# A change to a kernel

A Trainium2 kernel in raw Bass. Each change is traced through the code before it is run; then its result is given, and at the end why.

## The inputs

The reference program's inputs, by name, type and shape:

~~~text
x: float32 [8, 512, 512]
ctx_512: float32 [8, 64, 128]
L0_xattn_Wq: float32 [512, 512]
L0_xattn_Wkv_expand: float32 [1024, 128]
L0_xattn_Wout: float32 [512, 512]
L0_ffn_router_w: float32 [8, 512]
L0_ffn_wg: float32 [8, 512, 256]
L0_ffn_wu: float32 [8, 512, 256]
L0_ffn_wd: float32 [8, 256, 512]
L0_ffn_sg_w: float32 [512, 256]
L0_ffn_sg_b: float32 [256]
L0_ffn_su_w: float32 [512, 256]
L0_ffn_su_b: float32 [256]
L0_ffn_sd_w: float32 [256, 512]
L0_ffn_sd_b: float32 [512]
~~~

## The kernel

This version passes the check below. Parts that the changes do not touch are left out, as marked.

~~~python
import concourse.bass as bass
from concourse import mybir
from contextlib import ExitStack
F32 = mybir.dt.float32
F16 = mybir.dt.float16
I32 = mybir.dt.int32
U32 = mybir.dt.uint32
ALU = mybir.AluOpType
ACT = mybir.ActivationFunctionType
AX = mybir.AxisListType
P = 128
B, S, H = 8, 512, 512
NH, HD = 16, 32
SK, L = 64, 128
E, I = 8, 256
C = H // P
CI = I // P
PAIRS = NH // 2
HPC = P // HD
TPB = S // P
T = B * S // P
TOKENS = T * P
SLOTS = 2 * T + E - 1
VW = HD + 1
ROW = H + E
Y_RING = 4
ADD_BEHIND = 6
# ... lines 28 to 36 stand in the diff
GU = C * 2 * I
WE = GU + CI * H
PIECE = 512
PIECES = WE // PIECE
W_UP = 2.0 ** 14
X_UP = 2.0 ** 11
# ... lines 43 to 46 left out
M_CTX, M_WK, M_WV, M_WQ, M_WO, M_GU, M_DOWN, M_BIAS, M_R = range(9)
N_MAG = 9
MAGS = N_MAG - M_WO
(S_K, S_V, S_EXP, S_X1, S_GU, S_HID, S_BASE, S_R, S_TMP, S_TMP2) = range(10)
N_SC = 10
def xattn_moe(nc, x, ctxT, wqT, wkT, wvT, woT, routerT, experts, shared, sh_b, sd_b, out):
# ... lines 53 to 56 left out
    with stack:
        def sb(name, shape, dt=F32):
            return stack.enter_context(nc.sbuf_tensor(name, shape, dt))
        def sem(name):
            return stack.enter_context(nc.semaphore(name))
# ... lines 62 to 70 left out
        ctx_sb, wk_sb, wv_sb, wq_raw, wo_raw, sh_raw, r_raw = staged
        ctx_sb = ctx_sb.rearrange("p (b d k) -> p b d k", b=B, d=2)
        w_sh = sb("w_sh", [P, 2, WE], F16)
        w_q = sb("w_q", [P, 2, C * H], F16)
        w_o = sb("w_o", [P, 2, C * H], F16)
        w_r = sb("w_r", [P, 2, C * E], F16)
# ... lines 77 to 81 left out
        k_bd = k_bd.rearrange("p (v c h k) -> p v c h k", v=2, c=C, h=HPC)
        v_bd = v_bd.rearrange("p (v r h w) -> p v r h w", v=2, r=PAIRS, h=2)
        bd_flat = kv_store[:, sum(sizes[:2]):]
# ... lines 85 to 91 stand in the diff
        mag_max = sb("mag_max", [MAGS, 2])
        mag_diag = sb("mag_diag", [MAGS, 2, MAGS])
        ones_rows = sb("ones_rows", [MAGS, P])
        pow2 = sb("pow2", [P, N_MAG])
        inv2 = sb("inv2", [P, N_MAG])
        sc = sb("sc", [P, N_SC])
# ... lines 98 to 106 left out
        probs = sb("probs", [P, NH, SK])
        probsT = sb("probsT", [P, 2, PAIRS, P], F16)
        attn = sb("attn", [P, NH, HD])
        attnT = sb("attnT", [P, 2, C, P], F16)
        xy = sb("xy", [P, 2, H])
# ... lines 112 to 117 stand in the diff
        tabs = sb("tabs", [P, 4 * SLOTS])
        piece = sb("piece", [P, PIECE])
# ... lines 120 to 163 left out
        GATE_BANK, UP_BANK, DOWN_BANK, XG_BANK, RANK_BANK, HOT_BANK = (5, 7), (2, 3), (0, 1), (4, 6), 4, 6
# ... lines 165 to 167 left out
        y_w = sb("y_w", [P, 2, 1])
        y_w_terms = sb("y_w_terms", [P, E])
        psum = stack.enter_context(nc.psum_tensor("psum", [P, 8, 512], F32))
        def bank(n, k=1):
            return psum[:, n:n + k, :].rearrange("p n w -> p (n w)")
        def flat(t4):
            return t4.rearrange("p c q -> p (c q)")
        waits_met = sem("waits_met")
        ctx_in, wq_in, wo_in, wsh_in, bias_in = [sem(n) for n in ("ctx_in", "wq_in", "wo_in", "wsh_in", "bias_in")]
# ... lines 177 to 184 stand in the diff
            sem(n) for n in ("expert_in", "e_mags", "e_mags_stored", "e_mags_back", "e_chain", "e_scales_ready",
                             "piece_hi", "piece_split")]
        xa_loaded = [sem(f"xa_loaded{i}") for i in range(2)]
        xr_loaded = [sem(f"xr_loaded{i}") for i in range(2)]
        ln_chain = [sem("ln1_chain"), sem("ln2_chain")]
        ln_var = [sem("ln1_var"), sem("ln2_var")]
        ln_eps = [sem("ln1_eps"), sem("ln2_eps")]
        ln_pow = [sem("ln1_pow"), sem("ln2_pow")]
# ... lines 193 to 200 stand in the diff
            "attnT_mm", "attnT_hi", "attnT_ready", "proj_mm", "x1_ready", "x1b_ready")]
        xn2_ready, xn2T_mm, xn2T_hi, xn2T_ready, xT_stored, router_mm, logits_ready, logits_stored, base_stored = [
            sem(n) for n in ("xn2_ready", "xn2T_mm", "xn2T_hi", "xn2T_ready", "xT_stored", "router_mm",
                             "logits_ready", "logits_stored", "base_stored")]
        xn2_stored = [sem(f"xn2_stored{i}") for i in range(2)]
        route_const, route_chain, both_ready, rank_mm = [sem(n) for n in (
            "route_const", "route_chain", "both_ready", "rank_mm")]
        hot_ready, hot_used = sem("hot_ready"), sem("hot_used")
        gather_ready, add_ready, experts_ready, tables_ready = [sem(n) for n in (
            "gather_ready", "add_ready", "experts_ready", "tables_ready")]
        adds_ready, add_turn = sem("adds_ready"), sem("add_turn")
        y_added = [sem(f"y_added{i}") for i in range(2)]
        gathered = [sem(f"gathered{i}") for i in range(4)]
        shared_in = [sem(f"shared_in{i}") for i in range(4)]
        base_back = [sem(f"base_back{i}") for i in range(Y_RING)]
        y_stored = [sem(f"y_stored{i}") for i in range(Y_RING)]
# ... lines 217 to 224 stand in the diff
            if not isinstance(value, int) or value > 0:
                eng.wait_ge(semaphore, value)
        def plain(eng):
            eng.sem_inc(waits_met, 1)
# ... lines 229 to 244 left out
        def elive(n):
            return 0 <= n < ENTRIES
# ... lines 247 to 264 left out
        def _(sp):
# ... lines 266 to 280 left out
            def step(b, j):
                tile = TPB * b + j
                t3, t5, t6 = tile - 3, tile - 5, tile - 6
# ... lines 284 to 287 left out
                if live(t5):
                    sp.wait_ge(x1b_ready, t5 + 1)
                    sp.dma_start(out[bass.ds(t5 * P, P), :], base).then_inc(base_stored, 16)
                if live(t6):
                    sp.wait_ge(logits_ready, t6 + 1)
                    sp.dma_start(xn_dram[bass.ds(t6 * P, P), H:ROW],
# ... lines 294 to 301 stand in the diff
                if j == 0 and e is not None:
                    sp.wait_ge(expert_in, 16 * e)
                    load_expert(e)
                if live(t5):
                    sp.wait_ge(xn2_ready, t5 + 1)
                    sp.dma_start(xn_dram[bass.ds(t5 * P, P), 0:H], xn2[:, (j + 1) % 2, 0:H]
                                 ).then_inc(xn2_stored[(j + 1) % 2], 16)
                    sp.wait_ge(xn2T_ready, t5 + 1)
# ... lines 310 to 313 left out
            def load_shared(n):
                if n >= 4:
                    sp.wait_ge(up_mm, n - 3)
                else:
                    sp.wait_ge((q_mm, scores_mm, av_mm, av_mm)[n], T)
# ... lines 319 to 321 left out
            def load_base(n):
                if n >= Y_RING:
                    sp.wait_ge(y_stored[n % Y_RING], 16 * (n // Y_RING))
                sp.wait_ge(base_stored, 16 * (n + 1))
                sp.dma_start(y[:, n % Y_RING, :], out[n * P:(n + 1) * P, :]).then_inc(base_back[n % Y_RING], 16)
            def store_shared(n):
                sp.wait_ge(y_ready, n + 1)
                sp.dma_start(out[n * P:(n + 1) * P, :], y[:, n % Y_RING, :]).then_inc(y_stored[n % Y_RING], 16)
            def entry(n):
                if 0 <= n - 3 < T:
                    store_shared(n - 3)
# ... lines 333 to 343 left out
            sp.dma_start(wo_raw, woT).then_inc(wo_in, 16)
# ... lines 345 to 372 left out
            for t in range(3, SLOTS):
                before_t = sp.value_load(adds_before[0:1, t - 1:t], min_val=16, max_val=16 * SLOTS)
                sp.wait_ge(y_added[(t - 1) % 2], before_t)
                sp.sem_inc(add_turn, 1)
# ... lines 377 to 393 stand in the diff
            def inv_std(which, tile):
                pool.wait_ge(ln_var[which], tile + 1)
                wait(pool, (xn1_ready, xn2_ready)[which], tile)
                plain(pool)
                pool.tensor_scalar(rstd[:, which, 0:1], moments[:, which, 1:2], EPS, None, ALU.add).then_inc(ln_eps[which], 1)
# ... lines 399 to 405 left out
            def low_piece(e, k):
                pool.wait_ge(piece_hi, 2 * (e * PIECES + k + 1))
# ... lines 408 to 413 stand in the diff
                    plain(pool)
                    pool.tensor_copy(k_bd[rows, :, :, h, :], k_all[rows, :, :, bass.ds(b * SK, SK)]).then_inc(k_bd_ready, 1)
                    pool.wait_ge(k_bd_ready, HPC * b + h + 1)
            def batch_values(b):
                for h in range(2):
                    rows = slice(SK * h, SK * h + SK)
                    plain(pool)
                    pool.tensor_copy(v_bd[rows, :, :, h, 0:HD],
                                     v_all[rows, :, bass.ds(b, 1), :, :].rearrange("p v o r d -> p v (o r) d")
                                     ).then_inc(v_bd_ready, 1)
# ... lines 424 to 430 stand in the diff
                if j == 3 and live(t3):
                    wait(pool, av_mm, t3)
                    if isinstance(t3, int) and t3 == 0:
                        pool.wait_ge(v_split, 4)
                    pool.wait_ge(ln_rstd[0], tile + 1)
# ... lines 436 to 441 stand in the diff
                        pool.wait_ge(k_split, 1)
# ... lines 443 to 448 stand in the diff
                    pool.wait_ge(x1_ready, t4 + 1)
                    wait(pool, base_stored, 16 * t4)
                    if isinstance(t4, int) and t4 == 0:
                        pool.wait_ge(bias_in, 32)
# ... lines 453 to 458 stand in the diff
            with pool.Fori(2, B) as b:
                for j in range(TPB):
# ... lines 461 to 466 stand in the diff
            pool.memset(tri, 1.0).then_inc(route_const, 1)
            pool.memset(ones_pp, 1.0).then_inc(route_const, 1)
            pool.wait_ge(route_const, 1)
            pool.affine_select(out=tri, in_=tri, compare_op=ALU.is_ge, fill=0.0, base=-1,
# ... lines 471 to 475 left out
            iota(steps128.rearrange("p (e t) -> p e t", **te), [[0, E], [P, T]], 0, 0)
            iota(iota_p16, [[1, P]], 0, 0)
            iota(iota_s, [[1, SLOTS]], 0, 0)
            iota(iota_s16, [[1, SLOTS]], 0, 0)
# ... lines 480 to 485 stand in the diff
            pool.wait_ge(logits_stored, 16 * T)
            def gather(t):
                wait(pool, y_w_ready, t - 3)
                pool.indirect_dma_start(x_in[:, t % 4, :], None, xn_dram,
                                        bass.IndirectOffsetOnAxis(gather_at[:, t:t + 1], 0)
                                        ).then_inc(gathered[t % 4], 16)
            def add(t):
                pool.wait_ge(y_ready, T + t + 1)
                wait(pool, y_added[t % 2], 16 * (t // 2))
                if t in (1, 2):
                    pool.wait_ge(y_added[(t - 1) % 2], 16 * ((t + 1) // 2))
                wait(pool, add_turn, t - 2)
                pool.indirect_dma_start(out, bass.IndirectOffsetOnAxis(add_at[:, t:t + 1], 0),
                                        y[:, t % Y_RING, :], None, bounds_check=TOKENS - 1, oob_is_err=False,
                                        compute_op=ALU.add).then_inc(y_added[t % 2], 16)
# ... lines 501 to 506 stand in the diff
                        pool.wait_ge(y_stored[i], 16 * T // Y_RING)
                if t >= ADD_BEHIND:
                    add(t - ADD_BEHIND)
            for i in range(2):
                pool.wait_ge(y_added[i], 16 * ((SLOTS + 1 - i) // 2))
        @block.scalar
        def _(act):
            def copy(dst, src, scale, done):
                act.activation(dst, src, ACT.Copy, scale=scale).then_inc(done, 1)
            def first_weights():
                act.wait_ge(scales_ready, 1)
# ... lines 518 to 520 left out
                for b in (0, 4):
                    act.wait_ge(v_mm, b + 4)
                    for h in range(2):
                        copy(*value_parts(0, b, h), sc[SK * h:SK * h + SK, S_V:S_V + 1], v_hi)
            def more_weights():
# ... lines 526 to 535 stand in the diff
                act.wait_ge(e_scales_ready, e + 1)
                wait(act, piece_split, e * PIECES + k)
                plain(act)
                copy(split_piece(e, 0, k), raw_piece(e, k), esc_now, piece_hi)
                copy(piece[:, :], raw_piece(e, k), esc_now, piece_hi)
            def step(b, j):
                tile = TPB * b + j
                t1, t2, t3, t4, t5, t6 = [tile - n for n in range(1, 7)]
# ... lines 544 to 552 left out
                if live(t2):
                    act.wait_ge(q_mm, t2 + 1)
                    copy(flat(qT[:, 0, :, :]), bank(5), Q_DOWN, qT_hi)
                if live(t4):
                    act.wait_ge(attnT_mm, t4 + 1)
                    copy(flat(attnT[:, 0, :, :]), bank(4), 1.0, attnT_hi)
                if live(t3):
                    for n in range(2):
                        act.wait_ge(probsT_mm, 2 * t3 + n + 1)
                        copy(probsT_flat[:, 4 * P * n:4 * P * n + 4 * P], bank(n), P_UP, probsT_hi)
                if live(t5):
                    act.wait_ge(xn2T_mm, t5 + 1)
                    wait(act, xT_stored, 16 * t5)
                    copy(flat(xn2T[:, 0, :, :]), bank(6), X_UP, xn2T_hi)
# ... lines 567 to 574 stand in the diff
                                   scale=rstd[:, 0, 1:2]).then_inc(xn1_ready, 1)
                if pieces:
                    high_piece(e, pieces[0])
                entry_amid(tile, entry)
                if live(t2):
                    act.wait_ge(shifted, t2 + 1)
                    act.activation(probs[:, :, :], probs[:, :, :], ACT.Exp, scale=sc[:, S_EXP:S_EXP + 1]).then_inc(probs_ready, 1)
# ... lines 582 to 585 left out
            def entry(n):
                m, k = n - 1, n - 2
                t, tm, tk = ranked(n), ranked(m), ranked(k)
# ... lines 589 to 595 left out
                if elive(m):
                    wait(act, hid_ready, m)
                    if tm is None:
# ... lines 599 to 604 left out
                        wait(act, down_mm, m - 1)
                        copy(flat(hidT[:, m % 2, 0, :, :]), hid[:, :], sc[:, S_HID:S_HID + 1], hidT_hi)
                    else:
                        if tm == 0:
                            act.wait_ge(tables_ready, 1)
# ... lines 610 to 615 stand in the diff
            links = [0]
            def link(ins):
# ... lines 618 to 620 left out
            def magnitude(col, src):
                dve.tensor_reduce(mags[:, col:col + 1], src, AX.X, ALU.max, apply_absolute_value=True).then_inc(mags_ready, 1)
# ... lines 623 to 634 left out
            def col(table, n):
                return table[:, n:n + 1]
            def low(dst, src, scale, high, done):
                dve.scalar_tensor_tensor(dst, src, scale, high, ALU.mult, ALU.subtract).then_inc(done, 1)
            def first_weights():
# ... lines 640 to 655 left out
                for n, b in enumerate((0, 4)):
                    for h in range(2):
                        dve.wait_ge(v_hi, 2 * n + h + 1)
                        dst, src = value_parts(1, b, h)
# ... lines 660 to 663 left out
            def more_scales():
# ... lines 665 to 685 left out
                link(dve.tensor_scalar(inv_g, inv_g, col(sc, S_GU), None, ALU.mult))
                link(dve.tensor_scalar(sh_bias[:, CI:2 * CI], sh_bias[:, CI:2 * CI], col(inv2, M_GU), X_UP * W_UP,
                                       ALU.mult, ALU.mult))
# ... lines 689 to 703 stand in the diff
                dve.wait_ge(ln_chain[which], tile + 1)
                plain(dve)
                dve.bn_aggr(moments[:, which, :], stats[:, which, :]).then_inc(ln_var[which], 1)
            def expert_magnitudes(e, n):
                if n == 0:
                    dve.wait_ge(expert_in, 16 * (e + 1))
                    wait(dve, e_mags_stored, 16 * e)
                start, size = ((0, GU // 2), (GU // 2, GU // 2), (GU, WE - GU))[n]
# ... lines 712 to 714 left out
            def expert_scales(e):
# ... lines 716 to 728 left out
                after(dve.tensor_scalar(i2.bitcast(I32), p2.bitcast(I32), -1.0, float(0x7F000000), ALU.mult, ALU.add))
                dve.tensor_scalar(esc[:, bass.ds(e, 1), :].rearrange("p o n -> p (o n)"), i2, W_UP, None, ALU.mult
# ... lines 731 to 737 stand in the diff
                    stage_stats(0, x_in[:, j % 2, 0:H], tile)
                if e is not None and j in ((1, 2, 3) if isinstance(b, int) and b == 0 else (0, 2, 3)):
                    expert_magnitudes(e, max(0, j - 1))
# ... lines 741 to 748 stand in the diff
                                      ALU.subtract).then_inc(attnT_ready, 1)
                if live(t3):
                    for n in range(2):
# ... lines 752 to 760 stand in the diff
                entry_amid(tile, entry)
                if live(t2):
# ... lines 763 to 773 stand in the diff
                                      ALU.subtract).then_inc(shifted, 1)
                if live(t4):
                    dve.wait_ge(proj_mm, t4 + 1)
                    dve.wait_ge(xr_loaded[j % 2], 16 * (TPB // 2 * b + j // 2 - 1))
                    wait(dve, x1b_ready, t4)
                    wait(dve, xn2_ready, t4)
                    dve.scalar_tensor_tensor(x1, bank(4), col(sc, S_X1), x_in[:, 2 + j % 2, 0:H], ALU.mult,
                                             ALU.add).then_inc(x1_ready, 1)
                    dve.wait_ge(x1_ready, t4 + 1)
                    stage_stats(1, x1, t4)
                if live(t3):
                    dve.wait_ge(av_mm, t3 + 1)
                    av = psum[:, 0:2, 0:4 * 2 * VW].rearrange("p n (q w) -> p n q w", w=VW)
                    dve.reciprocal(recip[:, :].rearrange("p (n q) -> p n q", n=2), av[:, :, :, HD]).then_inc(recip_ready, 1)
                    dve.wait_ge(recip_ready, t3 + 1)
                    wait(dve, attnT_mm, t3)
                    dve.tensor_tensor(attn[:, :, :].rearrange("p (n q) d -> p n q d", n=2), av[:, :, :, 0:HD],
                                      recip[:, :].rearrange("p (n q) -> p n q", n=2)[:, :, :, None].to_broadcast(
                                          [P, 2, NH // 2, HD]), ALU.mult).then_inc(attn_ready, 1)
                if j == 0 and found(b - 1) is not None:
                    expert_scales(b - 1)
                if isinstance(b, int) and (b, j) == (0, 0):
# ... lines 796 to 803 stand in the diff
                ins.then_inc(route_chain, 1)
# ... lines 805 to 935 left out
            def entry(n):
                m, k = n - 1, n - 2
                t, tm, tk = ranked(n), ranked(m), ranked(k)
                if tk is not None:
                    dve.wait_ge(hidT_hi, k + 1)
                    dve.tensor_tensor(flat(hidT[:, k % 2, 1, :, :]), psum[:, HT_BANK[k % 2], 0:I],
                                      flat(hidT[:, k % 2, 0, :, :]), ALU.subtract).then_inc(hidT_ready, 1)
# ... lines 943 to 945 left out
                if tm is not None:
                    if tm == 0:
                        dve.wait_ge(tables_ready, 1)
                    dve.wait_ge(gathered[tm % 4], 16 * (tm // 4 + 1))
                    wait(dve, y_w_ready, tm)
# ... lines 951 to 957 stand in the diff
                    dve.wait_ge(up_mm, m + 1)
                    if tm is None:
                        wait(dve, hidT_ready, m)
# ... lines 961 to 967 left out
                        low(flat(hidT[:, m % 2, 1, :, :]), hid[:, :], col(sc, S_HID), flat(hidT[:, m % 2, 0, :, :]), hidT_ready)
                    else:
                        if tm == 0:
                            dve.wait_ge(hidT_ready, m)
# ... lines 972 to 990 stand in the diff
        @block.tensor
        def _(pe):
            def transposes(dst, src, n, done):
                for c in range(n):
                    last = pe.transpose(dst[:, c * P:(c + 1) * P], src[:, c * P:(c + 1) * P], ident[:, :])
                last.then_inc(done, 1)
            PASSES = ((0, 0), (0, 1), (1, 0))
            def product(dst, lhsT, rhs, n, done=None):
                for c in range(n):
                    for a, z in PASSES:
                        last = pe.matmul(dst, lhsT(a, c), rhs(z, c), start=(c == 0 and a == z == 0),
# ... lines 1002 to 1018 left out
            def first_products():
                pe.wait_ge(ctx_in, 4 * 16)
                for c in range(C):
                    last = pe.matmul(psum[:, c, :].rearrange("p (b k) -> p b k", b=B), wk_sb[:, c * P:(c + 1) * P],
                                     ctx_sb[:, :, 0, :], start=True, stop=True)
                last.then_inc(k_mm, 1)
                spread_magnitudes(0, M_WO)
                pe.wait_ge(scales_ready, 1)
                for b in range(4):
                    values(b)
                pe.wait_ge(k_split, 1)
# ... lines 1030 to 1036 stand in the diff
                        for a, z in PASSES:
                            last = pe.matmul(dst[:, o * P:(o + 1) * P], weights(a, c, o), xT[:, z, c, :],
                                             start=(c == 0 and a == z == 0), stop=(c == C - 1 and a == 1))
                last.then_inc(done, 1)
            def step(b, j):
                tile = TPB * b + j
                t1, t2, t3, t4, t5 = [tile - n for n in range(1, 6)]
                if live(t2):
                    pe.wait_ge(xn1T_ready, t2 + 1)
                    wait(pe, qT_ready, t2)
                    if isinstance(t2, int) and t2 == 0:
                        pe.wait_ge(wq_split, 1)
# ... lines 1049 to 1064 left out
                if live(t1):
                    pe.wait_ge(xn1_ready, t1 + 1)
                    wait(pe, xn1T_ready, t1)
                    transposes(bank(7), xn1[:, :], C, xn1T_mm)
                entry_amid(tile, entry)
                if live(t2):
                    pe.wait_ge(qT_ready, t2 + 1)
                    if isinstance(t2, int) and t2 == 0:
                        pe.wait_ge(v_split, 4)
                    wait(pe, shifted, t2)
                    if j == 2:
                        pe.wait_ge(k_bd_ready, HPC * (b + 1))
                    for c in range(C):
# ... lines 1078 to 1089 stand in the diff
                    if j == 3:
                        pe.wait_ge(v_bd_ready, 2 * (b + 1))
                    for r in range(PAIRS):
                        dst = psum[:, r // 4, (r % 4) * 2 * VW:(r % 4 + 1) * 2 * VW]
                        for a, z in PASSES:
                            last = pe.matmul(dst, probsT[:, a, r, :], v_bd[:, z, r, :, :].rearrange("p h w -> p (h w)"),
                                             start=(a == z == 0), stop=(a == 1))
                    last.then_inc(av_mm, 1)
# ... lines 1098 to 1104 stand in the diff
            def rank():
                pe.wait_ge(both_ready, 1)
# ... lines 1107 to 1110 left out
            def hot(quad):
                half, n = quad // (QUADS // 2), quad % 2
                pe.wait_ge(hot_ready, 16 * (quad + 1))
                for k in range(2):
                    for i in range(4):
                        last = pe.matmul(psum[:, HOT_BANK, half * SLOTS:(half + 1) * SLOTS], hot_lo[:, n, k, i, :],
# ... lines 1117 to 1124 left out
            def entry(n):
                m, k = n - 1, n - 2
                t, tm, tk = ranked(n), ranked(m), ranked(k)
# ... lines 1128 to 1131 left out
                if tk is not None:
                    pe.wait_ge(hid_ready, k + 1)
                    wait(pe, hidT_ready, k - 1)
                    transposes(bank(HT_BANK[k % 2]), hid, CI, hidT_mm)
                if t is not None:
                    pe.wait_ge(gathered[t % 4], 16 * (t // 4 + 1))
                    wait(pe, xgT_ready, t - 1)
                    transposes(bank(XG_BANK[t % 2]), x_in[:, t % 4, :], C, xg_mm)
                if elive(m):
# ... lines 1141 to 1147 stand in the diff
                        turned(bank(UP_BANK[m % 2]), xgT[m % 4],
                               lambda v, c, o: w_sh[:, v, c * 2 * I + I + o * P:c * 2 * I + I + (o + 1) * P], CI, up_mm)
                    else:
                        pe.wait_ge(xgT_ready, tm + 1)
                        e = expert_now[tm % 2]
                        product(bank(GU_BANK[m % 2]), chunks(xgT[m % 4]),
# ... lines 1154 to 1160 stand in the diff
                        product(bank(DOWN_BANK[k % 2]), chunks(hidT[:, k % 2]), columns(w_sh, H, GU), CI, down_mm)
                    else:
                        e = expert_now[tk % 2]
                        product(bank(DOWN_BANK[k % 2]), chunks(hidT[:, k % 2]),
                                lambda v, c: expert_part(e, v, GU + c * H, H), CI, down_mm)
                if t is not None:
                    if t == 0:
                        pe.wait_ge(experts_ready, 1)
                        pe.wait_ge(piece_split, E * PIECES)
# ... lines 1170 to 1203 left out
~~~

## The check

Each version is built for the chip and then run in the instruction-level simulator with its race detector on. The run must end, and the outputs must be finite and agree with the reference within bounds. A version can fail by a data race, a semaphore race, a deadlock, NaN or inf, wrong values, a read of memory that it has not written, or a refusal by the build. The simulator fills memory that was never written with NaN and refuses most reads of bytes that still belong to an earlier tile.

## Change 1, to the kernel above

~~~diff
--- before.py
+++ after.py
@@ -28,9 +28,11 @@
 LAG = 6
 ROUTE_AT = 10
 HOT_AT = ROUTE_AT + 7
+GATHER_AFTER = 25
 ENTRIES = T + SLOTS
 EPS = 1e-5
 BIG = 3.4e38
+MASKED = -3.0e38
 FAR = 8192.0
 TINY = 2.0 ** -50
 SCALE = float(HD) ** -0.5
@@ -85,7 +87,8 @@
         ident = sb("ident", [P, P])
         sh_bias = sb("sh_bias", [P, 4])
         sd_bias = sb("sd_bias", [P, H])
-        mask = sb("mask", [P, SK])
+        ident16 = sb("ident16", [P, P], mybir.dt.bfloat16)
+        too_late = sb("too_late", [P, SK], mybir.dt.bfloat16)
         minus_half = sb("minus_half", [P, 1])
         mags = sb("mags", [P, N_MAG])
         maxima = sb("maxima", [P, N_MAG])
@@ -112,6 +115,8 @@
         x1, base = xy[:, 0, :], xy[:, 1, :]
         xn2 = sb("xn2", [P, 2, ROW])
         xn2T = sb("xn2T", [P, 2, C, P], F16)
+        xn2T_f = sb("xn2T_f", [P, H])
+        y_part = sb("y_part", [P, H])
         silu_g = sb("silu_g", [P, I])
         hid = sb("hid", [P, I])
         hidT = sb("hidT", [P, 2, 2, CI, P], F16)
@@ -177,8 +182,7 @@
         const_made, const_ready, kv_zeroed = sem("const_made"), sem("const_ready"), sem("kv_zeroed")
         mags_ready, mags_turned, diag_ready, mags_spread, scale_chain, scales_ready = [sem(n) for n in (
             "mags_ready", "mags_turned", "diag_ready", "mags_spread", "scale_chain", "scales_ready")]
-        wq_hi, wq_split, wo_hi, wo_split, wsh_hi, wsh_split = [sem(n) for n in (
-            "wq_hi", "wq_split", "wo_hi", "wo_split", "wsh_hi", "wsh_split")]
+        wq_hi, wq_split, wo_split, wsh_split = [sem(n) for n in ("wq_hi", "wq_split", "wo_split", "wsh_split")]
         k_mm, k_hi, k_split, v_mm, v_hi, v_split, k_bd_ready, v_bd_ready = [sem(n) for n in (
             "k_mm", "k_hi", "k_split", "v_mm", "v_hi", "v_split", "k_bd_ready", "v_bd_ready")]
         expert_in, e_mags, e_mags_stored, e_mags_back, e_chain, e_scales_ready, piece_hi, piece_split = [
@@ -193,8 +197,7 @@
         ln_rstd = [sem("ln1_rstd"), sem("ln2_rstd")]
         xn1_ready, xn1T_mm, xn1T_hi, xn1T_ready, q_mm, qT_hi, qT_ready = [sem(n) for n in (
             "xn1_ready", "xn1T_mm", "xn1T_hi", "xn1T_ready", "q_mm", "qT_hi", "qT_ready")]
-        scores_mm, masked, max_ready, shifted, probs_ready = [sem(n) for n in (
-            "scores_mm", "masked", "max_ready", "shifted", "probs_ready")]
+        scores_mm, max_ready, shifted, probs_ready = [sem(n) for n in ("scores_mm", "max_ready", "shifted", "probs_ready")]
         probsT_mm, probsT_hi, probsT_ready, av_mm, recip_ready, attn_ready = [sem(n) for n in (
             "probsT_mm", "probsT_hi", "probsT_ready", "av_mm", "recip_ready", "attn_ready")]
         attnT_mm, attnT_hi, attnT_ready, proj_mm, x1_ready, x1b_ready = [sem(n) for n in (
@@ -217,8 +220,9 @@
         xg_mm, xgT_hi, xgT_ready, gate_mm, up_mm, silu_ready, hid_ready, hidT_mm, hidT_hi, hidT_ready = [
             sem(n) for n in ("xg_mm", "xgT_hi", "xgT_ready", "gate_mm", "up_mm", "silu_ready", "hid_ready", "hidT_mm",
                              "hidT_hi", "hidT_ready")]
-        down_mm, y_w_made, y_w_ready, y_ready = [sem(n) for n in (
-            "down_mm", "y_w_made", "y_w_ready", "y_ready")]
+        down_mm, y_part_ready, y_w_made, y_w_ready, y_ready = [sem(n) for n in (
+            "down_mm", "y_part_ready", "y_w_made", "y_w_ready", "y_ready")]
+        wo_scaled, wsh_scaled = sem("wo_scaled"), sem("wsh_scaled")
         def live(tile):
             return not isinstance(tile, int) or 0 <= tile < T
         def wait(eng, semaphore, value):
@@ -294,8 +298,8 @@
                                  logits[:, bass.ds(t6, 1), :].rearrange("p o e -> p (o e)")).then_inc(logits_stored, 16)
                 e = found(b + 1)
                 if j == 0 and isinstance(b, int) and b == 2:
-                    sp.wait_ge(wsh_split, 3)
-                    sp.wait_ge(wo_split, 1)
+                    sp.wait_ge(wsh_split, 7)
+                    sp.wait_ge(wo_split, 4)
                     sp.wait_ge(wq_split, 1)
                     sp.wait_ge(k_split, 1)
                     sp.wait_ge(v_split, 4)
@@ -377,17 +381,19 @@
         @block.gpsimd
         def _(pool):
             pool.memset(ident[:, :], 0.0).then_inc(const_made, 1)
-            pool.memset(mask[:, :], BIG).then_inc(const_made, 1)
+            pool.memset(too_late[:, :], 0.0).then_inc(const_made, 1)
             pool.memset(minus_half[:, :], -0.5).then_inc(const_made, 1)
             pool.wait_ge(const_made, 3)
             pool.affine_select(out=ident[:, :], in_=ident[:, :], compare_op=ALU.not_equal, fill=1.0, base=0,
                                pattern=[[-1, P]], channel_multiplier=1).then_inc(const_ready, 1)
-            pool.affine_select(out=mask[:, :], in_=mask[:, :], compare_op=ALU.is_ge, fill=-BIG, base=0,
+            pool.wait_ge(const_ready, 1)
+            pool.tensor_copy(ident16[:, :], ident[:, :]).then_inc(const_ready, 1)
+            pool.affine_select(out=too_late[:, :], in_=too_late[:, :], compare_op=ALU.is_ge, fill=MASKED, base=0,
                                pattern=[[-1, SK]], channel_multiplier=1).then_inc(const_ready, 1)
             pool.memset(ones_rows[:, :], 1.0).then_inc(const_ready, 1)
             pool.memset(bd_flat, 0.0).then_inc(kv_zeroed, 1)
             pool.wait_ge(kv_zeroed, 1)
-            pool.wait_ge(const_ready, 3)
+            pool.wait_ge(const_ready, 4)
             for h in range(2):
                 pool.memset(v_bd[SK * h:SK * h + SK, 0, :, h, HD:VW], 1.0).then_inc(kv_zeroed, 1)
             pool.wait_ge(kv_zeroed, 3)
@@ -408,6 +414,20 @@
                 plain(pool)
                 pool.tensor_tensor(split_piece(e, 1, k), piece[:, :], split_piece(e, 0, k),
                                    ALU.subtract).then_inc(piece_split, 1)
+            def low_weights(dst, scaled, start, size, done):
+                pool.tensor_tensor(dst[:, 1, start:start + size], scaled[:, start:start + size],
+                                   dst[:, 0, start:start + size], ALU.subtract).then_inc(done, 1)
+            def more_weights(tile):
+                if tile in (2, 3):
+                    pool.wait_ge(wo_scaled, 2)
+                    for k in range(2 * tile - 4, 2 * tile - 2):
+                        low_weights(w_o, wo_raw, k * PIECE, PIECE, wo_split)
+                if tile == 4:
+                    pool.wait_ge(wsh_scaled, 6)
+                    low_weights(w_r, r_raw, 0, C * E, wsh_split)
+                if tile in (5, 6, 7):
+                    for k in range(2 * tile - 10, 2 * tile - 8):
+                        low_weights(w_sh, sh_raw, k * PIECE, PIECE, wsh_split)
             def batch_keys(b):
                 for h in range(HPC):
                     rows = slice(HD * h, HD * h + HD)
@@ -424,7 +444,7 @@
                     pool.wait_ge(v_bd_ready, 2 * b + h + 1)
             def step(b, j):
                 tile = TPB * b + j
-                t2, t3, t4 = [tile - n for n in range(2, 5)]
+                t2, t3, t4, t5 = [tile - n for n in range(2, 6)]
                 e, pieces = pieces_at(b, j)
                 if live(tile):
                     inv_std(0, tile)
@@ -436,6 +456,11 @@
                     batch_values(b)
                 if pieces:
                     low_piece(e, pieces[0])
+                if live(t5):
+                    pool.wait_ge(xn2T_hi, 2 * (t5 + 1))
+                    plain(pool)
+                    pool.tensor_tensor(flat(xn2T[:, 1, :, :]), xn2T_f[:, :], flat(xn2T[:, 0, :, :]),
+                                       ALU.subtract).then_inc(xn2T_ready, 1)
                 if j == 1 and live(t2 + 1):
                     wait(pool, scores_mm, t2 + 1)
                     if isinstance(b, int) and b == 0:
@@ -443,6 +468,8 @@
                     pool.wait_ge(ln_rstd[0], tile + 1)
                     if pieces:
                         pool.wait_ge(piece_split, e * PIECES + pieces[0] + 1)
+                    if live(t5):
+                        pool.wait_ge(xn2T_ready, t5 + 1)
                     batch_keys(b)
                 if live(t4):
                     inv_std(1, t4)
@@ -453,6 +480,12 @@
                     pool.tensor_tensor(base, x1, sd_bias[:, :], ALU.add).then_inc(x1b_ready, 1)
                 if len(pieces) > 1:
                     low_piece(e, pieces[1])
+                if isinstance(tile, int):
+                    more_weights(tile)
+            def add_base(n):
+                pool.wait_ge(base_back[n % Y_RING], 16 * (n // Y_RING + 1))
+                pool.wait_ge(y_part_ready, n + 1)
+                pool.tensor_tensor(y[:, n % Y_RING, :], y[:, n % Y_RING, :], y_part[:, :], ALU.add).then_inc(y_ready, 1)
             for b in range(2):
                 for j in range(TPB):
                     step(b, j)
@@ -461,6 +494,9 @@
                     step(b, j)
             for tile in range(T, T + LAG):
                 step(tile // TPB, tile % TPB)
+                for n in range(2 * (tile - T) - 5, 2 * (tile - T) - 3):
+                    if n >= 0:
+                        add_base(n)
             pool.wait_ge(av_mm, T)
             pool.wait_ge(xn1T_mm, T)
             pool.wait_ge(x1_ready, T)
@@ -480,6 +516,8 @@
             iota(iota_e, [[1, E]], 0, 0)
             iota(token_no.rearrange("p (h t) -> p h t", h=2), [[0, 2], [P, T // 2]], 1, 1)
             iota(adds_before_f[:, 0, :], [[16, (SLOTS - 1) // 2], [0, 2]], 0, 0)
+            for n in range(2 * LAG - 5, GATHER_AFTER):
+                add_base(n)
             pool.wait_ge(gather_ready, 1)
             for i in range(2):
                 pool.wait_ge(xn2_stored[i], 16 * T // 2)
@@ -501,6 +539,9 @@
             for t in range(SLOTS + ADD_BEHIND):
                 if t < SLOTS:
                     gather(t)
+                if t == 3:
+                    for n in range(GATHER_AFTER, T):
+                        add_base(n)
                 if t == ADD_BEHIND:
                     pool.wait_ge(add_ready, 1)
                     for i in range(Y_RING):
@@ -526,10 +567,15 @@
                 act.wait_ge(wo_in, 16)
                 act.wait_ge(wsh_in, 32)
                 act.wait_ge(scales_ready, 2)
-                copy(w_o[:, 0, :], wo_raw, inv2[:, M_WO:M_WO + 1], wo_hi)
-                copy(w_sh[:, 0, 0:GU], sh_raw[:, 0:GU], inv2[:, M_GU:M_GU + 1], wsh_hi)
-                copy(w_sh[:, 0, GU:WE], sh_raw[:, GU:WE], inv2[:, M_DOWN:M_DOWN + 1], wsh_hi)
-                copy(w_r[:, 0, :], r_raw, inv2[:, M_R:M_R + 1], wsh_hi)
+                copy(w_o[:, 0, :], wo_raw, inv2[:, M_WO:M_WO + 1], wo_scaled)
+                copy(wo_raw, wo_raw, inv2[:, M_WO:M_WO + 1], wo_scaled)
+            def shared_weights():
+                copy(w_r[:, 0, :], r_raw, inv2[:, M_R:M_R + 1], wsh_scaled)
+                copy(r_raw, r_raw, inv2[:, M_R:M_R + 1], wsh_scaled)
+                copy(w_sh[:, 0, 0:GU], sh_raw[:, 0:GU], inv2[:, M_GU:M_GU + 1], wsh_scaled)
+                copy(sh_raw[:, 0:GU], sh_raw[:, 0:GU], inv2[:, M_GU:M_GU + 1], wsh_scaled)
+                copy(w_sh[:, 0, GU:WE], sh_raw[:, GU:WE], inv2[:, M_DOWN:M_DOWN + 1], wsh_scaled)
+                copy(sh_raw[:, GU:WE], sh_raw[:, GU:WE], inv2[:, M_DOWN:M_DOWN + 1], wsh_scaled)
             def high_piece(e, k):
                 which = 0 if k < GU // PIECE else 1
                 esc_now = esc[:, bass.ds(e, 1), which]
@@ -567,8 +613,13 @@
                 if live(t1):
                     act.wait_ge(xn1T_mm, t1 + 1)
                     copy(flat(xn1T[:, 0, :, :]), bank(7), X_UP, xn1T_hi)
+                if live(t5):
+                    wait(act, xn2T_ready, t5)
+                    copy(xn2T_f[:, :], bank(6), X_UP, xn2T_hi)
                 if isinstance(b, int) and (b, j) == (0, 2):
                     more_weights()
+                if isinstance(b, int) and (b, j) == (0, 3):
+                    shared_weights()
                 if live(tile):
                     act.wait_ge(ln_rstd[0], tile + 1)
                     act.activation(xn1[:, :], x_in[:, j % 2, 0:H], ACT.Identity, bias=rstd[:, 0, 2:3],
@@ -610,6 +661,10 @@
                         act.wait_ge(up_mm, m + 1)
                         act.activation(silu_g[:, :], psum[:, GU_BANK[m % 2], 0:I], ACT.Silu, scale=gate_scale_at[:, tm:tm + 1]
                                        ).then_inc(silu_ready, 1)
+                if 0 <= k < T:
+                    act.wait_ge(down_mm, k + 1)
+                    wait(act, y_ready, k)
+                    copy(y_part[:, :], bank(DOWN_BANK[k % 2]), sc[:, S_BASE:S_BASE + 1], y_part_ready)
             over_tiles(act, step, entry)
         @block.vector
         def _(dve):
@@ -689,15 +744,6 @@
                 link(dve.tensor_scalar(g, g, g, 2.0 ** -13 / W_UP, ALU.mult, ALU.mult))
                 link(dve.tensor_scalar(g, g, col(pow2, M_DOWN), None, ALU.mult))
                 dve.tensor_scalar(inv2[:, M_WO:N_MAG], inv2[:, M_WO:N_MAG], W_UP, None, ALU.mult).then_inc(scales_ready, 1)
-            def more_weights():
-                dve.wait_ge(scales_ready, 2)
-                dve.wait_ge(wo_hi, 1)
-                low(w_o[:, 1, :], wo_raw, col(inv2, M_WO), w_o[:, 0, :], wo_split)
-            def shared_weights():
-                dve.wait_ge(wsh_hi, 3)
-                low(w_sh[:, 1, 0:GU], sh_raw[:, 0:GU], col(inv2, M_GU), w_sh[:, 0, 0:GU], wsh_split)
-                low(w_sh[:, 1, GU:WE], sh_raw[:, GU:WE], col(inv2, M_DOWN), w_sh[:, 0, GU:WE], wsh_split)
-                low(w_r[:, 1, :], r_raw, col(inv2, M_R), w_r[:, 0, :], wsh_split)
             def stage_stats(which, src, tile):
                 wait(dve, ln_rstd[which], tile)
                 dve.bn_stats(stats[:, which, :], src).then_inc(ln_chain[which], 1)
@@ -731,7 +777,7 @@
                                   ).then_inc(e_scales_ready, 1)
             def step(b, j):
                 tile = TPB * b + j
-                t1, t2, t3, t4, t5 = [tile - n for n in range(1, 6)]
+                t1, t2, t3, t4 = [tile - n for n in range(1, 5)]
                 e = found(b)
                 if live(tile):
                     dve.wait_ge(xa_loaded[j % 2], 16 * (TPB // 2 * b + j // 2 + 1))
@@ -741,8 +787,6 @@
                 if live(t2):
                     dve.wait_ge(qT_hi, t2 + 1)
                     low(flat(qT[:, 1, :, :]), bank(5), Q_DOWN, flat(qT[:, 0, :, :]), qT_ready)
-                if isinstance(b, int) and (b, j) == (0, 2):
-                    more_weights()
                 if live(t4):
                     dve.wait_ge(attnT_hi, t4 + 1)
                     dve.tensor_tensor(flat(attnT[:, 1, :, :]), bank(4), flat(attnT[:, 0, :, :]),
@@ -752,9 +796,6 @@
                         dve.wait_ge(probsT_hi, 2 * t3 + n + 1)
                         low(probsT_flat[:, 8 * P + 4 * P * n:8 * P + 4 * P * n + 4 * P], bank(n), P_UP,
                             probsT_flat[:, 4 * P * n:4 * P * n + 4 * P], probsT_ready)
-                if live(t5):
-                    dve.wait_ge(xn2T_hi, t5 + 1)
-                    low(flat(xn2T[:, 1, :, :]), bank(6), X_UP, flat(xn2T[:, 0, :, :]), xn2T_ready)
                 if live(t1):
                     dve.wait_ge(xn1T_hi, t1 + 1)
                     low(flat(xn1T[:, 1, :, :]), bank(7), X_UP, flat(xn1T[:, 0, :, :]), xn1T_ready)
@@ -763,11 +804,6 @@
                     dve.wait_ge(scores_mm, t2 + 1)
                     wait(dve, probsT_mm, 2 * t2)
                     scores = bank(2, 2).rearrange("p (h k) -> p h k", k=SK)
-                    if j == 2:
-                        dve.tensor_tensor(probs[:, :, :], scores, mask[:, None, :].to_broadcast([P, NH, SK]),
-                                          ALU.min).then_inc(masked, 1)
-                        dve.wait_ge(masked, b + 1)
-                        scores = probs[:, :, :]
                     dve.tensor_reduce(head_max[:, :], scores, AX.X, ALU.max).then_inc(max_ready, 1)
                     dve.wait_ge(max_ready, t2 + 1)
                     dve.tensor_tensor(probs[:, :, :], scores, head_max[:, :, None].to_broadcast([P, NH, SK]),
@@ -796,8 +832,6 @@
                     first_weights()
                 if isinstance(b, int) and (b, j) == (0, 1):
                     more_scales()
-                if isinstance(b, int) and (b, j) == (0, 2):
-                    shared_weights()
             route_links = [0]
             def then(ins):
                 route_links[0] += 1
@@ -951,7 +985,8 @@
                     dve.scalar_tensor_tensor(y_w_terms[:, :], x_in[:, tm % 4, H:ROW], 1.0, y_scale_at[:, tm, :],
                                              ALU.mult, ALU.mult).then_inc(y_w_made, 1)
                     dve.wait_ge(y_w_made, tm + 1)
-                    dve.wait_ge(y_ready, m - 1)
+                    if tm >= 2:
+                        dve.wait_ge(y_ready, m - 1)
                     dve.tensor_reduce(y_w[:, tm % 2, :], y_w_terms[:, :], AX.X, ALU.add).then_inc(y_w_ready, 1)
                 if elive(m):
                     dve.wait_ge(silu_ready, m + 1)
@@ -972,19 +1007,14 @@
                         wait(dve, hidT_mm, tm)
                         dve.scalar_tensor_tensor(hid[:, :], psum[:, GU_BANK[m % 2], I:2 * I], up_scale_at[:, tm:tm + 1],
                                                  silu_g[:, :], ALU.mult, ALU.mult).then_inc(hid_ready, 1)
-                if elive(k):
+                if tk is not None:
                     dve.wait_ge(down_mm, k + 1)
-                    if tk is None:
-                        dve.wait_ge(base_back[k % Y_RING], 16 * (k // Y_RING + 1))
-                        dve.scalar_tensor_tensor(y[:, k % Y_RING, :], bank(DOWN_BANK[k % 2]), col(sc, S_BASE),
-                                                 y[:, k % Y_RING, :], ALU.mult, ALU.add).then_inc(y_ready, 1)
+                    if tk < Y_RING:
+                        dve.wait_ge(y_stored[k % Y_RING], 16 * (k // Y_RING))
                     else:
-                        if tk < Y_RING:
-                            dve.wait_ge(y_stored[k % Y_RING], 16 * (k // Y_RING))
-                        else:
-                            dve.wait_ge(y_added[tk % 2], 16 * (tk // 2 - 1))
-                        dve.tensor_scalar(y[:, k % Y_RING, :], bank(DOWN_BANK[k % 2]), y_w[:, tk % 2, :], None, ALU.mult
-                                          ).then_inc(y_ready, 1)
+                        dve.wait_ge(y_added[tk % 2], 16 * (tk // 2 - 1))
+                    dve.tensor_scalar(y[:, k % Y_RING, :], bank(DOWN_BANK[k % 2]), y_w[:, tk % 2, :], None, ALU.mult
+                                      ).then_inc(y_ready, 1)
                 route(n)
             dve.wait_ge(const_ready, 2)
             over_tiles(dve, step, entry)
@@ -1030,7 +1060,7 @@
                 for b in range(4, B):
                     values(b)
                 pe.wait_ge(v_split, 2)
-            pe.wait_ge(const_ready, 3)
+            pe.wait_ge(const_ready, 4)
             def turned(dst, xT, weights, n, done):
                 for o in range(n):
                     for c in range(C):
@@ -1078,12 +1108,15 @@
                         dst = psum[:, 2 + c // 2, (c % 2) * 2 * P:(c % 2) * 2 * P + 2 * P]
                         for a, z in PASSES:
                             last = pe.matmul(dst, qT[:, a, c, :], k_bd[:, z, c, :, :].rearrange("p h k -> p (h k)"),
-                                             start=(a == z == 0), stop=(a == 1))
+                                             start=(a == z == 0), stop=(a == 1 and j != 2))
+                        if j == 2:
+                            last = pe.matmul(dst.rearrange("p (h k) -> p h k", k=SK), ident16[:, :],
+                                             too_late[:, None, :].to_broadcast([P, HPC, SK]), start=False, stop=True)
                     last.then_inc(scores_mm, 1)
                 if live(t4):
                     pe.wait_ge(attnT_ready, t4 + 1)
                     if isinstance(t4, int) and t4 == 0:
-                        pe.wait_ge(wo_split, 1)
+                        pe.wait_ge(wo_split, 4)
                     product(bank(4), chunks(attnT), columns(w_o, H), C, proj_mm)
                 if live(t3):
                     pe.wait_ge(probsT_ready, 2 * (t3 + 1))
@@ -1098,7 +1131,7 @@
                 if live(t5):
                     pe.wait_ge(xn2T_ready, t5 + 1)
                     if isinstance(t5, int) and t5 == 0:
-                        pe.wait_ge(wsh_split, 3)
+                        pe.wait_ge(wsh_split, 1)
                     product(psum[:, 6, 0:E], chunks(xn2T), columns(w_r, E), C, router_mm)
                 if isinstance(b, int) and (b, j) == (0, 0):
                     first_products()
@@ -1141,7 +1174,7 @@
                     wait(pe, hid_ready, m - 1)
                     if tm is None:
                         if m == 0:
-                            pe.wait_ge(wsh_split, 3)
+                            pe.wait_ge(wsh_split, 7)
                         pe.wait_ge(shared_in[m % 4], 16 * (m // 4 + 1))
                         turned(bank(GATE_BANK[m % 2]), xgT[m % 4],
                                lambda v, c, o: w_sh[:, v, c * 2 * I + o * P:c * 2 * I + (o + 1) * P], CI, gate_mm)
@@ -1154,7 +1187,7 @@
                                 lambda v, c: expert_part(e, v, c * 2 * I, 2 * I), C, up_mm)
                 if elive(k):
                     pe.wait_ge(hidT_ready, k + 1)
-                    wait(pe, y_ready, k - 1)
+                    wait(pe, y_part_ready if k - 2 < T else y_ready, k - 1)
                     if k < 2:
                         pe.wait_ge(attn_ready, T)
                     if tk is None:
~~~

### Trace

1. The hunks in diff order.
 - Constants GATHER_AFTER=25 and MASKED=-3e38 are added.
 - `mask` goes; bf16 `ident16` and `too_late`, and fp32 `xn2T_f` and `y_part`, come in.
 - Semaphores: `wo_hi`, `wsh_hi`, `masked` go; `y_part_ready`, `wo_scaled`, `wsh_scaled` come in.
 - SP waits `wsh_split` 7 and `wo_split` 4.
 - Pool builds the constants (`const_ready` now reaches 4).
 - Pool gains the weight low parts, the xn2T low part and `add_base`, which increments `y_ready`.
 - Pool calls `add_base` in the tail steps, after the iotas, and after `gather(3)`.
 - ACT scales weights in place, writes `xn2T_f` and writes `y_part`.
 - DVE loses those jobs and the shared-entry y write, and its `y_ready` wait gains `if tm >= 2`.
 - PE adds a mask matmul to the scores and changes counts; the down product waits on `y_part_ready` or `y_ready`.

2. Constants. `ident16` is copied after `pool.wait_ge(const_ready, 1)`, so ident has landed. `too_late` is zeroed under `const_made` 3, then selected. The increments on `const_ready` are ident, ident16, too_late and ones_rows, which makes 4. PE waits for 4. The fill -3e38 lies inside the bf16 range, and all these tiles are in SBUF, which Pool may write.

3. Mask matmul. For j == 2, each c writes 256 columns of bank 2 + c//2, then adds `ident16` times `too_late` with `start=False`. Two groups share a bank. Does the second group's start damage the first? The Trainium skill (PSUM) says a first_mm clears bits and not data over the bank, and each c finishes its adds before the next c starts, so no partial sum is lost. The identity's zeros times -3e38 give zero, not NaN. The `masked` wait leaves with its only writer; DVE now reads scores after `scores_mm`, which rides on the last matmul.

4. Weights. T = 8*512/128 = 32; GU = 4*512 = 2048, WE = 2048 + 2*512 = 3072, PIECES = 6. Pool tile 2 does w_o pieces 0 and 1, tile 3 does 2 and 3: `wo_split` 4 over C*H = 2048 columns. Tile 4 does w_r (`wsh_split` 1), tiles 5 to 7 do w_sh pieces 0 to 5, total 7. These match the waits of 4, 1 and 7. ACT writes `w_o[:, 0]` and then scales `wo_raw` in place; Pool waits for `wo_scaled` 2, and for six on the shared side. Every low part therefore reads finished data. Tiles 0 to 7 are plain integers, because `range(2)` runs before the Fori, so `more_weights` is reached.

5. xn2T. ACT makes two increments per tile on `xn2T_hi`; Pool waits for 2*(t5+1), subtracts, and increments `xn2T_ready`. ACT overwrites `xn2T_f` only after `wait(act, xn2T_ready, t5)`. The router matmul into bank 6 follows `xn2T_ready`, hence both ACT reads of bank 6. This closes.

6. The `add_base` calls. For tile-T = 2 the range is -1..0, giving n = 0; then 1,2; 3,4; 5,6. Then `range(7, 25)`, then 25..31 at t == 3. Each n from 0 to 31 comes once. For n = 0: ACT waits `down_mm` 1, copies `y_part`; Pool waits `base_back[0]` 16 and `y_part_ready` 1, adds, and `y_ready` becomes 1. For n = 1, ACT waits `y_ready` 1 before overwriting `y_part`. The single buffer is safe through the shared entries.

7. PE down banks. For k = 2 PE waits `y_part_ready` 1, so bank 0 has been read. For k = 33, `y_part_ready` 32; for k = 34, k-2 = 32 is not below T, so `y_ready` 33. All 33 increments are needed to reach that, so DVE's read for k = 32 is covered.

8. `y_ready` now has two writers: Pool for n < 32, DVE for k >= 32. Can DVE's first increment, in its entry(34) with k = 32, come before Pool's last, `add_base(31)`? DVE's own waits on that path are `down_mm` 33 and `y_stored[0]` 16*8 = 128. The second means store n = 28 is done, hence only `y_ready` 29.

9. Other paths are followed for the same question. In entry(34) DVE first handles m = 33, with `dve.wait_ge(silu_ready, m + 1)` = 34. ACT issues that Silu in its entry(34), after its entry(33) tail, where k = 31 made it `wait(act, y_ready, 31)`. So `add_base(30)` is done by then. That same tail is what produces `y_part_ready` 32, which only lets `add_base(31)` begin. PE's down product for k = 32 asks `y_part_ready` 31, no more.

10. The wait that could close it: `dve.wait_ge(y_ready, m - 1)` for tm = 1 (m = 33) would ask for 32, which is Pool's final increment, ahead of the k = 32 write. The changed line is `if tm >= 2:`, so tm = 0 and tm = 1 skip it. For tm = 2 it asks for 33 in entry(35), after the k = 32 increment has been issued.

11. Pool's side: `add_base(31)` follows `gather(3)` and waits `base_back[3]` 16*8 for a DMA that SP issues after `y_stored[3]` reaches 16*7. Entry(34) on PE needs `gather(2)` only, and DVE needs gathers 0 and 1. No printed line makes DVE's k = 32 follow that add. So `y_ready` can go from 31 to 32 by DVE's increment.

12. Who is misled: `store_shared(31)` has `sp.wait_ge(y_ready, 32)` and then reads `y[:, 3, :]` for DRAM. With DVE's increment counted, that store may run while Pool still adds base into slot 3. One value of the semaphore can be reached by either engine's unordered increment. Pool's own `add(0)` waits for 33 and is sound, since 33 includes both.

13. Deadlock check: `add_base` up to 24 sits before the `gather_ready` wait. It needs SP's base loads, stores, and ACT's copies of shared entries. The iotas stand before the calls, so DVE's route constants from Pool are not held back. Parts of the routing are left out, and no printed cycle appears. The growth in SBUF is about 4.3 KB per partition; the total cannot be formed from the printed lines.

14. Weighing: the masking, weight and xn2T moves close on their counts. The handover of `y_ready` from Pool to DVE at 31/32 is open and does not depend on data; a detector that judges by order sees it on any schedule. A data race on `y[:, 3, :]` follows from the same gap but is secondary to the ambiguous wait. The forecast is a semaphore race on `y_ready`.

Verdict before the run: it fails with a semaphore race (chance of passing: 12 in 100).

### Result

The version failed with a semaphore race.

~~~text
SemaphoreRace: DVE (I-5669) increments semaphore 227:y_ready from 32 to 33 and is not ordered after SP (I-770)'s wait for it >= 32, which can be met by Pool (I-2276) (incremented it to 32) and also by this update: on hardware the wait may pass after either.
~~~

## Trying a fix

Steps 8 to 12 found it: DVE's I-5669 is the k = 32 write, SP's I-770 the wait in `store_shared(31)`, Pool's I-2276 `add_base(31)`. Step 10's `if tm >= 2:` skips the ordering wait. The repair must restore it at tm = 1, where it asks for 32.

~~~diff
--- before.py
+++ after.py
@@ -986,5 +986,5 @@
                                              ALU.mult, ALU.mult).then_inc(y_w_made, 1)
                     dve.wait_ge(y_w_made, tm + 1)
-                    if tm >= 2:
+                    if tm >= 1:
                         dve.wait_ge(y_ready, m - 1)
                     dve.tensor_reduce(y_w[:, tm % 2, :], y_w_terms[:, :], AX.X, ALU.add).then_inc(y_w_ready, 1)
~~~

At tm = 1 DVE waits for 32, which only Pool's increments can supply, so its increment to 33 follows every increment that SP's wait counts. The new risk is a deadlock: `add_base(31)` needs `gather(3)`, base load 31 and `y_part_ready` 32. No printed line ties those to DVE's later work, but SP's load order is left out. A race hidden by the first stop is the other risk; a pass is likely. Chance of passing: 87 in 100.

The patched version passed the check.

The patched version passed in the simulator and was not run on a chip. The patch cures the fault: at tm = 1 DVE now waits for Pool's last `y_ready` increment before making its own first. It gives up an overlap, since DVE's later work in that entry waits for `add_base(31)`. "The repair must restore it at tm = 1" says too much; giving Pool's adds a semaphore of their own, with the waits for each engine's writes recounted, would also stop DVE's increments from meeting SP's wait.

## Why change 1 failed

By the settled rule for waits for at least a count, where every increment is 1, as here on `y_ready`, an increment that the wait did not count must be ordered after the wait or after the increments that it counted. DVE's first was neither. Before the change DVE made every `y_ready` increment, in order.

By the code a chip could be harmed: SP may store `y[:, 3, :]` before `y_part` is added to the base there, giving wrong rows of `out` (not run).

The trace in hindsight. The forecast was right. Step 8 asked about the two writers, step 9 followed DVE's paths to `y_ready` 31, and step 10 found that `if tm >= 2:` skips 32.

Step 13 is false in a number: "about 4.3 KB per partition". The new tiles take 2048 + 2048 + 256 + 128 bytes and `mask` gave back 256, net 4224. Its "The iotas stand before the calls" holds only for n = 7 to 24 of the calls up to 24: those for n = 0 to 6 stand in the tail steps, before the iotas. Step 12 has the add the wrong way round: slot 3 already holds the base, and Pool adds `y_part` to it.

Step 13's deadlock check rests on left-out routing lines, and the entry numbers in steps 9 to 11 rest on `ranked`, whose definition is left out. The patched version keeps the mask, weight and xn2T edits and passed with them, so it settles for the simulator that they and the restored wait bring no deadlock. The slot 3 race of step 14 was not reported by a run of its own. By the code it is gone, since the store's wait for 32 can now be met only after `add_base(31)`.

To carry over. When part of a job moves to another engine but both engines still increment one semaphore, check for each wait on it that every increment the wait does not count is ordered after the wait or after the increments that it counts. The place to look first is the second engine's first increment, at the handover count.
